# A change to a kernel

A Trainium2 kernel in raw Bass. Each change is traced through the code before it is run; then its result is given, and at the end why.

## The inputs

From the reference program:

~~~python
kernel_name = 'mk_adaln_d1_jaxref_r4_969ac7'
_drawn_inputs = setup_inputs
def setup_inputs(seed: int=0):
    np.random.seed(seed)
    _w = jnp.asarray
    def _L0_attn_setup():
        import jax, jax.numpy as jnp
        import numpy as np
        HIDDEN = 512
        NUM_HEADS = 16
        HEAD_DIM = HIDDEN // NUM_HEADS
        RANK = 64
        BATCH = 1
        SEQ = 512
        key = jax.random.key(seed)
        k1, k2, k3, k4, k5 = jax.random.split(key, 5)
        s_in = 0.02
        return {'hidden_states': jax.random.normal(k1, (BATCH, SEQ, HIDDEN), jnp.float32), 'Wq': jax.random.normal(k2, (RANK, HIDDEN), jnp.float32) * s_in, 'Wk': jax.random.normal(k3, (RANK, HIDDEN), jnp.float32) * s_in, 'Wv': jax.random.normal(k4, (HIDDEN, HIDDEN), jnp.float32) * s_in, 'Wo': jax.random.normal(k5, (HIDDEN, HIDDEN), jnp.float32) * s_in}
    _L0_attn_in = _L0_attn_setup()
    def _L0_ffn_setup():
        import math
        import jax, jax.numpy as jnp
        import numpy as np
        DIM = 512
        RANK = 8
        B, T = (4, 1024)
        def _orthogonal(key, n):
            a = jax.random.normal(key, (n, n), dtype=jnp.float32)
            q, r = jnp.linalg.qr(a)
            q = q * jnp.sign(jnp.diagonal(r))[None, :]
            return q
        key = jax.random.key(seed)
        kx, kf = jax.random.split(key)
        x = jax.random.normal(kx, (B, T, DIM), dtype=jnp.float32)
        fkeys = jax.random.split(kf, RANK)
        factors = jnp.stack([_orthogonal(fkeys[r], DIM) * (r + 1) ** (-0.5) for r in range(RANK)])
        bias = jnp.zeros((DIM,), dtype=jnp.float32)
        return {'x': x, 'factors': factors, 'bias': bias}
    _L0_ffn_in = _L0_ffn_setup()
    _L0_c = _w((lambda *s: np.random.randn(*s).astype(np.float32) * 0.05)(4, 512))
    _L0_wmod = _w((lambda *s: np.random.randn(*s).astype(np.float32) * 0.05)(512, 6 * 512) * 512 ** (-0.5))
    _d = {'L0_attn_hidden_states': _L0_attn_in['hidden_states'], 'L0_attn_Wq': _L0_attn_in['Wq'], 'L0_attn_Wk': _L0_attn_in['Wk'], 'L0_attn_Wv': _L0_attn_in['Wv'], 'L0_attn_Wo': _L0_attn_in['Wo'], 'L0_ffn_factors': _L0_ffn_in['factors'], 'L0_ffn_bias': _L0_ffn_in['bias'], 'L0_c': _L0_c, 'L0_wmod': _L0_wmod}
    _x0 = _d['L0_attn_hidden_states']
    _d['L0_attn_hidden_states'] = jax.random.normal(jax.random.fold_in(jax.random.key(seed), 1), (4, 1024, 512), dtype=_x0.dtype)
    del _x0
    return _d
def setup_inputs(seed=0):
    import zlib
    import numpy as np
    out = dict(_drawn_inputs(seed))
    spreads = {'L0_ffn_bias': (0.0, 0.877)}
    factors = {'L0_attn_Wq': 7.96, 'L0_attn_Wk': 7.449, 'L0_attn_Wv': 7.243, 'L0_attn_Wo': 7.234}
    for name, (base, spread) in spreads.items():
        noise = np.random.default_rng([zlib.crc32(name.encode()), seed]).standard_normal(out[name].shape)
        drawn = base * np.exp(spread * noise) if base else spread * noise
        out[name] = jnp.asarray(drawn.astype(out[name].dtype))
    for name, factor in factors.items():
        out[name] = (out[name] * factor).astype(out[name].dtype)
    return out
~~~

## The kernel

This version passes the check below. Parts that the changes do not touch are left out, as marked.

~~~python
from contextlib import ExitStack
import concourse.bass as bass
from concourse import mybir
F32 = mybir.dt.float32
F32R = mybir.dt.float32r
ACT = mybir.ActivationFunctionType
ALU = mybir.AluOpType
AX_X = mybir.AxisListType.X
P = 128
EPS = 1e-5
GATE_STEPS = 4
GATE_FLOOR = 0.25
SA, CA, GA, SB, CB, GB = range(6)
def adaln_block(nc, x, wqk_t, wv, wo_t, factors, bias, c_t, wmod, out):
    tokens, D = x.shape
    B = c_t.shape[1] // (D // P)
    C = D // P
    TB = tokens // B // P
    T = tokens // P
    PAIRS, PB = T // 2, TB // 2
    KEYS = TB * P
    R = wqk_t.shape[1] // 2
    NF = factors.shape[0]
    HALF = TB // 2
    NS = 3
    FSCALE = 1.0 / float(NF) ** 0.5
    assert (P, D, R, C, TB, B) == (128, 512, 64, 4, 8, 4) and KEYS == 2 * D
    x_pairs = x.rearrange("(g u p) d -> g p u d", u=2, p=P)
    out_pairs = out.rearrange("(g u p) d -> g p u d", u=2, p=P)
    gate_rows = nc.dram_tensor("gate_rows", [2, B, D], F32, kind="Internal").ap()
    with ExitStack() as ctx:
        def sb(name, shape, dt=F32, stack=ctx):
            return stack.enter_context(nc.sbuf_tensor(name, shape, dt))
        def bank(name, columns=D):
            return ctx.enter_context(nc.psum_tensor(name, [P, columns], F32))
        def sem(name):
            return ctx.enter_context(nc.semaphore(name))
        ident = sb("ident", [P, P])
        c_sb = sb("c_sb", [P, C, B])
        silu_den = sb("silu_den", [P, C, B])
        silu_c = sb("silu_c", [P, C, B])
        mod_t = sb("mod_t", [P, B, 4, C])
# ... lines 43 to 56 left out
        bias_bc = sb("bias_bc", [P, D])
        wvo_hi = sb("wvo_hi", [P, C, D], F32R)
        wvo_lo = sb("wvo_lo", [P, C, D], F32R)
        wqk_hi = sb("wqk_hi", [P, C, 2 * R], F32R)
# ... lines 61 to 66 left out
        qk_lo = sb("qk_lo", [P, PB, 2 * P], F32R)
        k_both = sb("k_both", [P, 2 * PB, 2 * P], F32R)
        gates = sb("gates", [P, 2, B, D])
        mod_rows = gates[0:B].rearrange("b a c d -> b (a c) d")
        with ExitStack() as setup:
            sb("under_x", [P, 2 * TB, D], F32, setup)
            sb("under_v_hi", [P, TB, D], F32, setup)
# ... lines 74 to 77 left out
            wqk_raw = sb("wqk_raw", [P, C, 2 * R], F32, setup)
# ... lines 79 to 82 left out
            f_stage = sb("f_stage", [P, NS, 2, D], F32, setup)
            sb("under_sum", [P, TB + C, D], F32, setup)
            f_sum = sb("f_sum", [P, C, D], F32, setup)
        wmod_sb = [wmod_0, wmod_1, wmod_2]
# ... lines 87 to 102 left out
        ps_s = bank("ps_s", KEYS)
        ps_t = [bank("ps_t0"), bank("ps_t1")]
        ps_v = bank("ps_v")
        ps_o = bank("ps_o")
        ps_y = bank("ps_y")
        ps_qk = bank("ps_qk")
        mod_banks = [ps_s[:, 0:D], ps_s[:, D:], ps_o[:], ps_y[:], ps_o[:], ps_y[:]]
        row_of = [0, 1, 2, 4, 5, 6]
        wvo_banks = [ps_v, ps_o, ps_y, ps_qk]
        c_loaded, wqk_loaded, bias_loaded, f0_loaded = (
            sem(n) for n in ("c_loaded", "wqk_loaded", "bias_loaded", "f0_loaded"))
        wmod_loaded = [[sem(f"wmod_loaded{i}_{k}") for k in range(C)] for i in range(3)]
        wv_loaded = [sem(f"wv_loaded{k}") for k in range(C)]
        wo_loaded = [sem(f"wo_loaded{k}") for k in range(C)]
        stage_loaded = [sem(f"stage_loaded{i}") for i in range(NS)]
# ... lines 118 to 120 left out
        gate_stored = [sem("ga_stored"), sem("gb_stored")]
        gate_loaded = [sem("ga_loaded"), sem("gb_loaded")]
        consts_set = sem("consts_set")
        ident_set = sem("ident_set")
        silu_exp, silu_steps = sem("silu_exp"), sem("silu_steps")
        mod_acc = sem("mod_acc")
        rows_done = sem("rows_done")
        mod_tps = sem("mod_tps")
        mod_t_done = sem("mod_t_done")
        wvo_acc, wvo_hi_done, wvo_lo_done = sem("wvo_acc"), sem("wvo_hi_done"), sem("wvo_lo_done")
        wqk_hi_done, wqk_lo_done = sem("wqk_hi_done"), sem("wqk_lo_done")
        f_added, f_hi_done, f_lo_done = sem("f_added"), sem("f_hi_done"), sem("f_lo_done")
        sp_passed, dve_passed, pool_passed = sem("sp_passed"), sem("dve_passed"), sem("pool_passed")
# ... lines 134 to 150 left out
        def wait(eng, semaphore, value):
            if not isinstance(value, int) or value > 0:
                eng.wait_ge(semaphore, value)
        def wait_alone(eng, passed, semaphore, value):
            eng.wait_ge(semaphore, value)
            eng.sem_inc(passed, 1)
        def batch_of(pair):
            return (pair >> 2) & (B - 1)
        def full(ap):
            return ap.bitcast(F32)
        block = ctx.enter_context(nc.Block())
        @block.sync
        def _(sp):
            def load_x(pair):
                if not isinstance(pair, int) or pair > 0:
                    wait_alone(sp, sp_passed, x_loaded, pair * 16)
                slot = (pair & (2 * PB - 1)) * 2
                sp.dma_start(x_ring[:, bass.ds(slot, 2), :], x_pairs[pair]).then_inc(x_loaded, 16)
            def store_pair(pair):
                wait_alone(sp, sp_passed, y_done, 2 * pair + 2)
                if not isinstance(pair, int) or pair > 0:
                    wait_alone(sp, sp_passed, y_stored, pair * 16)
                slot = (pair & (2 * PB - 1)) * 2
                sp.dma_start(out_pairs[pair], x_ring[:, bass.ds(slot, 2), :]).then_inc(y_stored, 16)
            def load_rows(to, source, k, loaded):
                sp.dma_start(to[:, k, :], source[P * k:P * (k + 1), :]).then_inc(loaded[k], 16)
            def load_wmod(i):
                for k in range(C):
                    load_rows(wmod_sb[i], wmod[:, 2 * D * i:2 * D * (i + 1)], k, wmod_loaded[i])
            def spread_gate(i, vector):
                sp.dma_start(gate_rows[i], mod_rows[:, row_of[vector], :]).then_inc(gate_stored[i], 16)
                sp.wait_ge(gate_stored[i], 16)
                sp.dma_start(gates[:, i].rearrange("p b d -> p (b d)"), gate_rows[i].rearrange(
                    "b d -> (b d)").partition_broadcast(P)).then_inc(gate_loaded[i], 16)
            sp.dma_start(c_sb[:].rearrange("p c b -> p (c b)"), c_t).then_inc(c_loaded, 16)
            load_wmod(0)
            load_x(0)
            sp.dma_start(wqk_raw[:], wqk_t.rearrange("(c p) n -> p c n", p=P)).then_inc(wqk_loaded, 16)
            for k in range(C):
                load_rows(wv_raw, wv, k, wv_loaded)
                load_rows(wo_raw, wo_t, k, wo_loaded)
            load_x(1)
            load_wmod(1)
            load_x(2)
            load_x(3)
            load_wmod(2)
            sp.dma_start(bias_bc[:], bias.partition_broadcast(P)).then_inc(bias_loaded, 16)
            load_x(4)
            load_x(5)
            sp.wait_ge(mod_acc, SB + 1)
            sp.dma_start(f_sum[:], factors[0].rearrange("(c p) n -> p c n", p=P)).then_inc(f0_loaded, 16)
            for i in range(2 * (NF - 1)):
                if i == NS:
                    sp.wait_ge(rows_done, 2 + GATE_STEPS)
                    sp.wait_ge(mod_tps, 1)
                    spread_gate(0, GA)
                wait(sp, f_added, i - NS + 1)
                src = factors[1 + i // 2].rearrange("(h c p) n -> h p c n", h=2, p=P)[i % 2]
                sp.dma_start(f_stage[:, i % NS], src).then_inc(stage_loaded[i % NS], 16)
            load_x(6)
            load_x(7)
            sp.wait_ge(rows_done, 4 + 2 * GATE_STEPS)
            sp.wait_ge(mod_tps, 2)
            spread_gate(1, GB)
            def turn_over(pair):
                store_pair(pair)
                wait_alone(sp, sp_passed, y_stored, pair * 16 + 16)
                load_x(pair + 2 * PB)
            turn_over(0)
# ... lines 220 to 230 left out
        def _(pe):
            def three(acc, a, b, first, last):
                (a_hi, a_lo), (b_hi, b_lo) = a, b
                nc.tensor.matmul(acc, a_hi, b_lo, start=first, stop=False)
                nc.tensor.matmul(acc, a_lo, b_hi, start=False, stop=False)
                return nc.tensor.matmul(acc, a_hi, b_hi, start=False, stop=last)
            def transposes(acc, source, n, base=0):
                for i in range(n):
                    last = nc.tensor.transpose(acc[:, P * i:P * (i + 1)],
                                               source[:, P * (base + i):P * (base + i + 1)], ident[:])
                return last
            def modulation(v):
                for k in range(C):
                    pe.wait_ge(wmod_loaded[v // 2][k], 16)
                    last = nc.tensor.matmul(mod_banks[v][0:B, :], silu_c[:, k, :],
                                            wmod_sb[v // 2][:, k, D * (v % 2):D * (v % 2 + 1)],
                                            start=(k == 0), stop=(k == C - 1))
                last.then_inc(mod_acc, 1)
            def modulation_columns(vectors):
                for i, v in enumerate(vectors):
                    for k in range(C):
                        at = (i * C + k) * B
                        last = nc.tensor.transpose(ps_t[0][:, at:at + B], mod_rows[:, row_of[v], P * k:P * (k + 1)],
                                                   ident[0:B, 0:B])
                last.then_inc(mod_tps, 1)
            def transpose_x(q):
                pe.wait_ge(xn_done, q + 1)
                wait(pe, h_f_done, q)
                transposes(ps_t[1], xn, C).then_inc(xt_ps, 1)
            def project_values(q, u):
                pe.wait_ge(h_lo_done, q + 1)
                wait(pe, v_lo_done, q)
                for k in range(C):
                    h = [part[:, k, P * u:P * (u + 1)] for part in (h_hi, h_lo)]
                    last = three(ps_v[:], h, (wvo_hi[:, k, :], wvo_lo[:, k, :]), k == 0, k == C - 1)
                last.then_inc(v_acc, 1)
            def project_qk(pair):
                wait(pe, qk_lo_done, pair)
                for k in range(C):
                    last = three(ps_qk[:, 0:2 * P], (wqk_hi[:, k, :], wqk_lo[:, k, :]),
                                 (h_hi[:, k, :], h_lo[:, k, :]), k == 0, k == C - 1)
                last.then_inc(qk_acc, 1)
            def scores(t, u, pair):
                pe.wait_ge(qs_hi_done, pair + 1)
                pe.wait_ge(qs_lo_done, pair + 1)
                pe.wait_ge(k_hi_done, (pair >> 2) * PB + PB)
                pe.wait_ge(k_lo_done, (pair >> 2) * PB + PB)
                wait(pe, exp_done, t)
                first = ((pair >> 2) & 1) * PB
                for n in range(2):
                    keys = k_both[:, bass.ds(first + 2 * n, 2), :]
                    acc = ps_s[:, D * n:D * (n + 1)]
                    nc.tensor.matmul(acc, qs_lo[:, P * u:P * (u + 1)], keys, start=True, stop=False)
                    last = nc.tensor.matmul(acc, qs_hi[:, P * u:P * (u + 1)], keys, start=False, stop=True)
                last.then_inc(s_acc, 1)
# ... lines 286 to 297 left out
            def attend(t, g, between=None):
# ... lines 299 to 301 left out
                for j in range(TB):
# ... lines 303 to 307 left out
                    last = three(ps_o[:], (pt_hi[:, j, :], pt_lo[:, j, :]), v, j == 0, j == TB - 1)
                last.then_inc(o_acc, 1)
            def feed_forward(t):
                pe.wait_ge(h2_lo_done, t + 1)
                wait(pe, ffn_done, t)
                for k in range(C):
                    last = three(ps_y[:], (h2_hi[:, k, :], h2_lo[:, k, :]),
                                 (f_hi[:, k, :], f_lo[:, k, :]), k == 0, k == C - 1)
                last.then_inc(y_acc, 1)
            def prep_pair(pair):
                for u in range(2):
                    if u:
                        pe.wait_ge(h_lo_done, 2 * pair + 2)
                        project_qk(pair)
                    transpose_x(2 * pair + u + 1)
                    project_values(2 * pair + u, u)
            def step(g, u, prep=True, next_x=True, following=True, older=2):
                t = 2 * g + u
                transpose_probs(t, prep)
                if older == 2:
# ... lines 328 to 335 left out
                if next_x:
                    pe.wait_ge(pt_lo_done, 2 * t + 2)
                    transpose_x(t + TB + 1)
                attend(t, g, t - 1 if older else None)
            pe.wait_ge(silu_steps, 3)
            modulation(SA)
            modulation(CA)
            pe.wait_ge(ident_set, 2)
            transpose_x(0)
            pe.wait_ge(rows_done, 2)
            modulation_columns((SA, CA))
            for k in range(C):
                pe.wait_ge(wv_loaded[k], 16)
                pe.wait_ge(wo_loaded[k], 16)
                for m in range(C):
                    last = nc.tensor.matmul(wvo_banks[m][:], wv_raw[:, k, P * m:P * (m + 1)], wo_raw[:, k, :],
                                            start=(k == 0), stop=(k == C - 1))
                    if k == C - 1:
                        last.then_inc(wvo_acc, 1)
            pe.wait_ge(wqk_lo_done, 1)
            pe.wait_ge(wvo_lo_done, C)
            prep_pair(0)
            modulation(GA)
            modulation(SB)
            with pe.Fori(1, PB) as pair:
                prep_pair(pair)
            scores(0, 0, 0)
            pe.wait_ge(rows_done, 3 + GATE_STEPS)
            modulation(CB)
            modulation(GB)
            pe.wait_ge(mod_t_done, 2)
            pe.wait_ge(rows_done, 4 + GATE_STEPS)
            modulation_columns((SB, CB))
            pe.wait_ge(mod_t_done, 4)
            pe.wait_ge(rows_done, 4 + 2 * GATE_STEPS)
            step(0, 0, older=0)
            step(0, 1, older=1)
            pe.wait_ge(f_hi_done, C)
            pe.wait_ge(f_lo_done, C)
            with pe.Fori(1, PAIRS - PB - 1) as g:
                for u in range(2):
                    step(g, u)
# ... lines 378 to 389 left out
        def _(act):
            def rounded(to, source):
                return nc.scalar.activation(to, source, ACT.Identity)
# ... lines 393 to 397 left out
            def normalize_x(q, u):
                act.wait_ge(nmr1_done, q + 1)
                wait(act, xt_ps, q)
                nc.scalar.activation(xn[:], x_ring[:, q & (2 * TB - 1), :], ACT.Identity,
                                     scale=rstd1[:, u:u + 1], bias=nmr1[:, u:u + 1]).then_inc(xn_done, 1)
            def modulate_x(q, b):
                act.wait_ge(xt_ps, q + 1)
                wait(act, h_lo_done, q)
                modulate(h_f, ps_t[1], b, 0).then_inc(h_f_done, 1)
            def values(q):
                act.wait_ge(v_acc, q + 1)
                rounded(v_hi[:, q & (2 * TB - 1), :], ps_v[:]).then_inc(v_hi_done, 1)
            def qk(pair):
                act.wait_ge(qk_acc, pair + 1)
                rounded(qk_hi[:, pair & (PB - 1), :], ps_qk[:, 0:2 * P]).then_inc(qk_hi_done, 1)
                rounded(k_both[0:R, pair & (2 * PB - 1), :], ps_qk[R:2 * R, 0:2 * P]).then_inc(k_hi_done, 1)
            def pair_q(pair):
                act.wait_ge(qk_hi_done, pair + 1)
                wait(act, s_acc, 2 * pair)
                source = full(qk_hi[0:R, pair & (PB - 1), :])
                rounded(qs_hi[0:R, :], source)
                rounded(qs_hi[R:2 * R, :], source).then_inc(qs_hi_done, 1)
            def exponentials(t, u):
                act.wait_ge(max_done, t + 1)
                nc.scalar.activation(probs[:], ps_s[:], ACT.Exp, bias=negmax[:, u:u + 1],
                                     accum_out=rowsum[:, u:u + 1]).then_inc(exp_done, 1)
# ... lines 424 to 453 left out
                    modulate_x1(t - 1, batch_of(g - 1 + u))
                if next_norm:
                    normalize_x(t + TB + 2, u)
            def prep_pair(pair):
                for u in range(2):
                    q = 2 * pair + u
                    if u:
                        qk(pair)
                    modulate_x(q + 1, batch_of(pair + u))
                    normalize_x(q + 2, u)
                    values(q)
            act.wait_ge(c_loaded, 16)
            nc.scalar.activation(silu_den[:], c_sb[:], ACT.Exp, scale=-1.0).then_inc(silu_exp, 1)
            normalize_x(0, 0)
            act.wait_ge(wqk_loaded, 16)
            rounded(wqk_hi[:], wqk_raw[:]).then_inc(wqk_hi_done, 1)
            act.wait_ge(mod_t_done, 2)
            modulate_x(0, 0)
            normalize_x(1, 1)
            for m in range(C):
                act.wait_ge(wvo_acc, m + 1)
                rounded(wvo_hi[:, m, :], wvo_banks[m][:]).then_inc(wvo_hi_done, 1)
            prep_pair(0)
            with act.Fori(1, PB) as pair:
                prep_pair(pair)
            pair_q(0)
            exponentials(0, 0)
            step(0, 0, older=0)
            act.wait_ge(f_added, 2 * (NF - 1))
            for k in range(C):
                rounded(f_hi[:, k, :], f_sum[:, k, :]).then_inc(f_hi_done, 1)
            act.wait_ge(mod_t_done, 4)
            step(0, 1, older=1)
            with act.Fori(1, PAIRS - PB - 1) as g:
                for u in range(2):
                    step(g, u)
# ... lines 490 to 499 left out
        def _(dve):
            def rest(to, whole, hi):
                return nc.vector.tensor_tensor(to, whole, full(hi), ALU.subtract)
            def x_stats(q, u):
                nc.vector.bn_stats(stats1[:, u, :], x_ring[:, q & (2 * TB - 1), :]).then_inc(stats1_done, 1)
                wait_alone(dve, dve_passed, stats1_done, q + 1)
                nc.vector.bn_aggr(mv1[:, u, :], stats1[:, u, :]).then_inc(mv1_done, 1)
            def h_parts(q, pair, u):
                dve.wait_ge(h_f_done, q + 1)
                wait(dve, qk_acc, pair)
                here = slice(P * u, P * (u + 1))
                nc.vector.tensor_copy(h_hi[:, :, here], h_f[:]).then_inc(h_hi_done, 1)
                dve.wait_ge(h_hi_done, q + 1)
                rest(h_lo[:, :, here], h_f[:], h_hi[:, :, here]).then_inc(h_lo_done, 1)
            def values(q):
                dve.wait_ge(v_hi_done, q + 1)
                slot = q & (2 * TB - 1)
                rest(v_lo[:, slot, :], ps_v[:], v_hi[:, slot, :]).then_inc(v_lo_done, 1)
            def qk(pair):
                dve.wait_ge(qk_hi_done, pair + 1)
                slot = pair & (PB - 1)
                dve.wait_ge(k_hi_done, pair + 1)
                rest(qk_lo[:, slot, :], ps_qk[:, 0:2 * P], qk_hi[:, slot, :]).then_inc(qk_lo_done, 1)
                dve.wait_ge(qk_lo_done, pair + 1)
                nc.vector.tensor_copy(k_both[R:2 * R, pair & (2 * PB - 1), :],
                                      full(qk_lo[R:2 * R, slot, :])).then_inc(k_lo_done, 1)
            def pair_q(pair):
                dve.wait_ge(qk_lo_done, pair + 1)
                wait(dve, s_acc, 2 * pair)
                source = full(qk_lo[0:R, pair & (PB - 1), :])
                nc.vector.tensor_copy(qs_lo[0:R, :], source)
                nc.vector.tensor_copy(qs_lo[R:2 * R, :], source).then_inc(qs_lo_done, 1)
            def row_max(t, u):
                dve.wait_ge(s_acc, t + 1)
                nc.vector.tensor_reduce(negmax[:, u:u + 1], ps_s[:], AX_X, ALU.max,
                                        negate=True).then_inc(max_done, 1)
# ... lines 536 to 556 left out
            def x1_stats(t, u):
                tile = x_ring[:, t & (2 * TB - 1), :]
                wait_alone(dve, dve_passed, x1_done, t + 1)
                nc.vector.bn_stats(stats2[:, u, :], tile).then_inc(stats2_done, 1)
                wait_alone(dve, dve_passed, stats2_done, t + 1)
                nc.vector.bn_aggr(mv2[:, u, :], stats2[:, u, :]).then_inc(mv2_done, 1)
            def ffn_out(t):
                dve.wait_ge(y_acc, t + 1)
                wait(dve, y_done, t)
                nc.vector.scalar_tensor_tensor(out=ffn[:], in0=ps_y[:], scalar=FSCALE, in1=bias_bc[:],
                                               op0=ALU.mult, op1=ALU.add).then_inc(ffn_done, 1)
            def step(g, u, prep=True, next_x=True, next_norm=True, following=True, older=2, last_pair=False):
                t = 2 * g + u
                probs_rest(t, 0)
                if older:
# ... lines 572 to 588 left out
                    h_parts(t + TB + 1, g + u + PB, 1 - u)
                if older:
                    h2_parts(t - 1)
                add_attention(t, u, batch_of(g))
            def prep_pair(pair):
                for u in range(2):
                    q = 2 * pair + u
                    if u:
                        qk(pair)
                    if u == 0:
                        wait_alone(dve, dve_passed, x_loaded, 16 * (pair + 2))
                    x_stats(q + 2, u)
                    h_parts(q + 1, pair + u, 1 - u)
                    values(q)
            nc.vector.memset(minus_half[:], -0.5).then_inc(consts_set, 1)
            dve.wait_ge(silu_exp, 1)
            nc.vector.tensor_scalar(silu_den[:], silu_den[:], 1.0, None, ALU.add).then_inc(silu_steps, 1)
            dve.wait_ge(silu_steps, 1)
            nc.vector.reciprocal(silu_den[:], silu_den[:]).then_inc(silu_steps, 1)
            dve.wait_ge(silu_steps, 2)
            nc.vector.tensor_tensor(silu_c[:], c_sb[:], silu_den[:], ALU.mult).then_inc(silu_steps, 1)
            dve.wait_ge(x_loaded, 16)
            x_stats(0, 0)
            x_stats(1, 1)
            rows = [0]
            def row(v):
                dve.wait_ge(mod_acc, v + 1)
                nc.vector.tensor_copy(mod_rows[:, row_of[v], :], mod_banks[v][0:B, :]).then_inc(rows_done, 1)
                rows[0] += 1
            def gate_row(v):
                dve.wait_ge(mod_acc, v + 1)
                acc, gate, sign = mod_banks[v][0:B, :], mod_rows[:, row_of[v], :], mod_rows[:, row_of[v] + 1, :]
                nc.vector.tensor_scalar(sign, acc, 0.0, 2.0, ALU.is_ge, ALU.mult).then_inc(rows_done, 1)
                dve.wait_ge(rows_done, rows[0] + 1)
                nc.vector.tensor_scalar(sign, sign, -1.0, None, ALU.add).then_inc(rows_done, 1)
                dve.wait_ge(rows_done, rows[0] + 2)
                nc.vector.tensor_tensor(gate, acc, sign, ALU.mult).then_inc(rows_done, 1)
                dve.wait_ge(rows_done, rows[0] + 3)
                nc.vector.scalar_tensor_tensor(out=gate, in0=gate, scalar=GATE_FLOOR, in1=sign,
                                               op0=ALU.max, op1=ALU.mult).then_inc(rows_done, 1)
                rows[0] += GATE_STEPS
            def columns(n):
                dve.wait_ge(mod_tps, n + 1)
                for i in range(2):
                    source = ps_t[0][:, i * C * B:(i + 1) * C * B].rearrange("p (c b) -> p b c", b=B)
                    nc.vector.tensor_scalar(mod_t[:, :, 2 * n + i, :], source, float(i), None,
                                            ALU.add).then_inc(mod_t_done, 1)
            row(SA)
            row(CA)
            columns(0)
            dve.wait_ge(wqk_hi_done, 1)
            rest(wqk_lo[:], wqk_raw[:], wqk_hi[:]).then_inc(wqk_lo_done, 1)
            h_parts(0, 0, 0)
            for m in range(C):
                dve.wait_ge(wvo_hi_done, m + 1)
                rest(wvo_lo[:, m, :], wvo_banks[m][:], wvo_hi[:, m, :]).then_inc(wvo_lo_done, 1)
            prep_pair(0)
            gate_row(GA)
            row(SB)
            with dve.Fori(1, PB) as pair:
                prep_pair(pair)
            pair_q(0)
            row_max(0, 0)
            row(CB)
            columns(1)
            gate_row(GB)
            dve.wait_ge(gate_loaded[0], 16)
            dve.wait_ge(bias_loaded, 16)
            step(0, 0, older=0)
            for k in range(C):
                dve.wait_ge(f_hi_done, k + 1)
                rest(f_lo[:, k, :], f_sum[:, k, :], f_hi[:, k, :]).then_inc(f_lo_done, 1)
            step(0, 1, older=1)
            with dve.Fori(1, PAIRS - PB - 1) as g:
                for u in range(2):
                    step(g, u)
# ... lines 665 to 676 left out
        def _(pool):
            def inverse_std(count, u, mv, ve, rstd, nmr, mv_done, ve_done, rstd_done, nmr_done):
# ... lines 679 to 684 left out
                nc.gpsimd.tensor_scalar(nmr[:, one], mv[:, u, 0:1], rstd[:, one], -1.0,
                                        ALU.mult, ALU.mult).then_inc(nmr_done, 1)
            def of_x(q, u):
                inverse_std(q + 1, u, mv1, ve1, rstd1, nmr1, mv1_done, ve1_done, rstd1_done, nmr1_done)
            def of_x1(t, u):
                inverse_std(t + 1, u, mv2, ve2, rstd2, nmr2, mv2_done, ve2_done, rstd2_done, nmr2_done)
            def result(t, b):
                wait_alone(pool, pool_passed, ffn_done, t + 1)
                nc.gpsimd.tensor_tensor(ffn[:], ffn[:], gates[:, 1, b, :], ALU.mult).then_inc(gated_done, 1)
                wait_alone(pool, pool_passed, gated_done, t + 1)
                tile = x_ring[:, t & (2 * TB - 1), :]
                nc.gpsimd.tensor_tensor(tile, ffn[:], tile, ALU.add).then_inc(y_done, 1)
            def step(g, u, next_norm=True, older=2):
                t = 2 * g + u
                if older == 2:
                    result(t - 2, batch_of(g - 1))
                if next_norm:
                    of_x(t + TB + 2, u)
                of_x1(t, u)
            nc.gpsimd.memset(ident[:], 0.0).then_inc(ident_set, 1)
            pool.wait_ge(ident_set, 1)
            nc.gpsimd.affine_select(out=ident[:], in_=ident[:], compare_op=ALU.not_equal, fill=1.0, base=0,
                                    pattern=[[-1, P]], channel_multiplier=1).then_inc(ident_set, 1)
            pool.wait_ge(consts_set, 1)
            of_x(0, 0)
            of_x(1, 1)
            def add_factor(i):
                pool.wait_ge(f0_loaded, 16)
                pool.wait_ge(stage_loaded[i % NS], 16 * (i // NS + 1))
                wait(pool, f_added, i - 1)
                half = f_sum[:, 2 * (i % 2):2 * (i % 2) + 2, :]
                nc.gpsimd.tensor_tensor(half, half, f_stage[:, i % NS], ALU.add).then_inc(f_added, 1)
            added = 0
            for q in range(2, TB + 2):
                of_x(q, q % 2)
                for _ in range((0, 0, 2, 2, 2, 2, 3, 3)[q - 2]):
                    add_factor(added)
                    added += 1
            step(0, 0, older=0)
            step(0, 1, older=1)
            pool.wait_ge(gate_loaded[1], 16)
            with pool.Fori(1, PAIRS - PB - 1) as g:
                for u in range(2):
# ... lines 728 to 733 left out
_NAMES = ["x", "wqk_t", "wv", "wo_t", "factors", "bias", "c_t", "wmod"]
def kernel(L0_attn_hidden_states, L0_attn_Wq, L0_attn_Wk, L0_attn_Wv, L0_attn_Wo, L0_ffn_factors,
# ... lines 736 to 754 left out
    for name, a in zip(_NAMES, laid_out):
        arrays[f"in_{name}"] = np.ascontiguousarray(a)
        args.append(nc.dram_tensor(f"in_{name}", a.shape, mybir.dt.from_np(a.dtype), kind="ExternalInput").ap())
    args.append(nc.dram_tensor("result", (batch * seq, dim), F32, kind="ExternalOutput").ap())
# ... lines 759 to 762 left out
~~~

## The check

Each version is built for the chip and then run in the instruction-level simulator with its race detector on. The run must end, and the outputs must be finite and agree with the reference within bounds. A version can fail by a data race, a semaphore race, a deadlock, NaN or inf, wrong values, a read of memory that it has not written, or a refusal by the build. The simulator fills memory that was never written with NaN and refuses most reads of bytes that still belong to an earlier tile.

## Change 1, to the kernel above

~~~diff
--- before.py
+++ after.py
@@ -8,7 +8,6 @@
 AX_X = mybir.AxisListType.X
 P = 128
 EPS = 1e-5
-GATE_STEPS = 4
 GATE_FLOOR = 0.25
 SA, CA, GA, SB, CB, GB = range(6)
 def adaln_block(nc, x, wqk_t, wv, wo_t, factors, bias, c_t, wmod, out):
@@ -23,6 +22,7 @@
     NF = factors.shape[0]
     HALF = TB // 2
     NS = 3
+    POOL_ADDS = 10
     FSCALE = 1.0 / float(NF) ** 0.5
     assert (P, D, R, C, TB, B) == (128, 512, 64, 4, 8, 4) and KEYS == 2 * D
     x_pairs = x.rearrange("(g u p) d -> g p u d", u=2, p=P)
@@ -67,7 +67,9 @@
         qk_lo = sb("qk_lo", [P, PB, 2 * P], F32R)
         k_both = sb("k_both", [P, 2 * PB, 2 * P], F32R)
         gates = sb("gates", [P, 2, B, D])
-        mod_rows = gates[0:B].rearrange("b a c d -> b (a c) d")
+        gate_row = [gates[0:B, 1, i, :] for i in range(2)]
+        gate_cols = sb("gate_cols", [P, 2, C * B])
+        gate_sign = sb("gate_sign", [P, 2, C * B])
         with ExitStack() as setup:
             sb("under_x", [P, 2 * TB, D], F32, setup)
             sb("under_v_hi", [P, TB, D], F32, setup)
@@ -106,8 +108,8 @@
         ps_o = bank("ps_o")
         ps_y = bank("ps_y")
         ps_qk = bank("ps_qk")
-        mod_banks = [ps_s[:, 0:D], ps_s[:, D:], ps_o[:], ps_y[:], ps_o[:], ps_y[:]]
-        row_of = [0, 1, 2, 4, 5, 6]
+        mod_cols = [b[:, at:at + C * B] for b in (ps_s[:, 0:D], ps_s[:, D:], ps_y[:]) for at in (0, C * B)]
+        gate_banks = [ps_o, ps_y]
         wvo_banks = [ps_v, ps_o, ps_y, ps_qk]
         c_loaded, wqk_loaded, bias_loaded, f0_loaded = (
             sem(n) for n in ("c_loaded", "wqk_loaded", "bias_loaded", "f0_loaded"))
@@ -124,9 +126,10 @@
         ident_set = sem("ident_set")
         silu_exp, silu_steps = sem("silu_exp"), sem("silu_steps")
         mod_acc = sem("mod_acc")
-        rows_done = sem("rows_done")
-        mod_tps = sem("mod_tps")
         mod_t_done = sem("mod_t_done")
+        gate_steps = [sem("ga_steps"), sem("gb_steps")]
+        gate_tps = [sem("ga_tps"), sem("gb_tps")]
+        gate_row_done = [sem("ga_row_done"), sem("gb_row_done")]
         wvo_acc, wvo_hi_done, wvo_lo_done = sem("wvo_acc"), sem("wvo_hi_done"), sem("wvo_lo_done")
         wqk_hi_done, wqk_lo_done = sem("wqk_hi_done"), sem("wqk_lo_done")
         f_added, f_hi_done, f_lo_done = sem("f_added"), sem("f_hi_done"), sem("f_lo_done")
@@ -177,41 +180,45 @@
             def load_wmod(i):
                 for k in range(C):
                     load_rows(wmod_sb[i], wmod[:, 2 * D * i:2 * D * (i + 1)], k, wmod_loaded[i])
-            def spread_gate(i, vector):
-                sp.dma_start(gate_rows[i], mod_rows[:, row_of[vector], :]).then_inc(gate_stored[i], 16)
+            def spread_gate(i):
+                sp.wait_ge(gate_row_done[i], 1)
+                sp.dma_start(gate_rows[i], gate_row[i]).then_inc(gate_stored[i], 16)
                 sp.wait_ge(gate_stored[i], 16)
                 sp.dma_start(gates[:, i].rearrange("p b d -> p (b d)"), gate_rows[i].rearrange(
                     "b d -> (b d)").partition_broadcast(P)).then_inc(gate_loaded[i], 16)
-            sp.dma_start(c_sb[:].rearrange("p c b -> p (c b)"), c_t).then_inc(c_loaded, 16)
-            load_wmod(0)
-            load_x(0)
-            sp.dma_start(wqk_raw[:], wqk_t.rearrange("(c p) n -> p c n", p=P)).then_inc(wqk_loaded, 16)
-            for k in range(C):
+            def load_v_and_o(k):
                 load_rows(wv_raw, wv, k, wv_loaded)
                 load_rows(wo_raw, wo_t, k, wo_loaded)
+            def load_factor(i):
+                wait(sp, f_added, i - NS + 1)
+                src = factors[1 + i // 2].rearrange("(h c p) n -> h p c n", h=2, p=P)[i % 2]
+                sp.dma_start(f_stage[:, i % NS], src).then_inc(stage_loaded[i % NS], 16)
+            sp.dma_start(c_sb[:].rearrange("p c b -> p (c b)"), c_t).then_inc(c_loaded, 16)
+            load_v_and_o(0)
+            load_v_and_o(1)
+            load_x(0)
+            load_v_and_o(2)
+            load_wmod(0)
+            load_v_and_o(3)
+            sp.dma_start(wqk_raw[:], wqk_t.rearrange("(c p) n -> p c n", p=P)).then_inc(wqk_loaded, 16)
             load_x(1)
             load_wmod(1)
             load_x(2)
+            load_wmod(2)
             load_x(3)
-            load_wmod(2)
-            sp.dma_start(bias_bc[:], bias.partition_broadcast(P)).then_inc(bias_loaded, 16)
-            load_x(4)
-            load_x(5)
             sp.wait_ge(mod_acc, SB + 1)
             sp.dma_start(f_sum[:], factors[0].rearrange("(c p) n -> p c n", p=P)).then_inc(f0_loaded, 16)
-            for i in range(2 * (NF - 1)):
-                if i == NS:
-                    sp.wait_ge(rows_done, 2 + GATE_STEPS)
-                    sp.wait_ge(mod_tps, 1)
-                    spread_gate(0, GA)
-                wait(sp, f_added, i - NS + 1)
-                src = factors[1 + i // 2].rearrange("(h c p) n -> h p c n", h=2, p=P)[i % 2]
-                sp.dma_start(f_stage[:, i % NS], src).then_inc(stage_loaded[i % NS], 16)
+            load_x(4)
+            for i in range(4):
+                load_factor(i)
+            spread_gate(0)
+            load_x(5)
+            sp.dma_start(bias_bc[:], bias.partition_broadcast(P)).then_inc(bias_loaded, 16)
+            for i in range(4, 2 * (NF - 1)):
+                load_factor(i)
             load_x(6)
+            spread_gate(1)
             load_x(7)
-            sp.wait_ge(rows_done, 4 + 2 * GATE_STEPS)
-            sp.wait_ge(mod_tps, 2)
-            spread_gate(1, GB)
             def turn_over(pair):
                 store_pair(pair)
                 wait_alone(sp, sp_passed, y_stored, pair * 16 + 16)
@@ -240,19 +247,20 @@
                                                source[:, P * (base + i):P * (base + i + 1)], ident[:])
                 return last
             def modulation(v):
+                for m in range(C):
+                    for k in range(C):
+                        pe.wait_ge(wmod_loaded[v // 2][k], 16)
+                        at = D * (v % 2) + P * m
+                        last = nc.tensor.matmul(mod_cols[v][:, B * m:B * (m + 1)],
+                                                wmod_sb[v // 2][:, k, at:at + P], silu_c[:, k, :],
+                                                start=(k == 0), stop=(k == C - 1))
+                last.then_inc(mod_acc, 1)
+            def transpose_gate(i):
+                pe.wait_ge(gate_steps[i], 4)
                 for k in range(C):
-                    pe.wait_ge(wmod_loaded[v // 2][k], 16)
-                    last = nc.tensor.matmul(mod_banks[v][0:B, :], silu_c[:, k, :],
-                                            wmod_sb[v // 2][:, k, D * (v % 2):D * (v % 2 + 1)],
-                                            start=(k == 0), stop=(k == C - 1))
-                last.then_inc(mod_acc, 1)
-            def modulation_columns(vectors):
-                for i, v in enumerate(vectors):
-                    for k in range(C):
-                        at = (i * C + k) * B
-                        last = nc.tensor.transpose(ps_t[0][:, at:at + B], mod_rows[:, row_of[v], P * k:P * (k + 1)],
-                                                   ident[0:B, 0:B])
-                last.then_inc(mod_tps, 1)
+                    last = nc.tensor.transpose(gate_banks[i][0:B, P * k:P * (k + 1)],
+                                               gate_cols[:, i, B * k:B * (k + 1)], ident[:])
+                last.then_inc(gate_tps[i], 1)
             def transpose_x(q):
                 pe.wait_ge(xn_done, q + 1)
                 wait(pe, h_f_done, q)
@@ -261,6 +269,8 @@
                 pe.wait_ge(h_lo_done, q + 1)
                 wait(pe, v_lo_done, q)
                 for k in range(C):
+                    if isinstance(q, int) and q == 0:
+                        pe.wait_ge(wvo_lo_done, k + 1)
                     h = [part[:, k, P * u:P * (u + 1)] for part in (h_hi, h_lo)]
                     last = three(ps_v[:], h, (wvo_hi[:, k, :], wvo_lo[:, k, :]), k == 0, k == C - 1)
                 last.then_inc(v_acc, 1)
@@ -308,20 +318,25 @@
                     last = three(ps_o[:], (pt_hi[:, j, :], pt_lo[:, j, :]), v, j == 0, j == TB - 1)
                 last.then_inc(o_acc, 1)
             def feed_forward(t):
+                pe.wait_ge(f_lo_done, C)
                 pe.wait_ge(h2_lo_done, t + 1)
                 wait(pe, ffn_done, t)
                 for k in range(C):
                     last = three(ps_y[:], (h2_hi[:, k, :], h2_lo[:, k, :]),
                                  (f_hi[:, k, :], f_lo[:, k, :]), k == 0, k == C - 1)
                 last.then_inc(y_acc, 1)
-            def prep_pair(pair):
+            def prep_pair(pair, first_scores=False):
                 for u in range(2):
                     if u:
                         pe.wait_ge(h_lo_done, 2 * pair + 2)
                         project_qk(pair)
                     transpose_x(2 * pair + u + 1)
+                    if u and first_scores:
+                        modulation(CB)
+                        modulation(GB)
+                        scores(0, 0, 0)
                     project_values(2 * pair + u, u)
-            def step(g, u, prep=True, next_x=True, following=True, older=2):
+            def step(g, u, prep=True, next_x=True, following=True, older=2, aside=None):
                 t = 2 * g + u
                 transpose_probs(t, prep)
                 if older == 2:
@@ -336,15 +351,10 @@
                 if next_x:
                     pe.wait_ge(pt_lo_done, 2 * t + 2)
                     transpose_x(t + TB + 1)
+                if aside is not None:
+                    aside()
                 attend(t, g, t - 1 if older else None)
-            pe.wait_ge(silu_steps, 3)
-            modulation(SA)
-            modulation(CA)
-            pe.wait_ge(ident_set, 2)
-            transpose_x(0)
-            pe.wait_ge(rows_done, 2)
-            modulation_columns((SA, CA))
-            for k in range(C):
+            def project_weights(k):
                 pe.wait_ge(wv_loaded[k], 16)
                 pe.wait_ge(wo_loaded[k], 16)
                 for m in range(C):
@@ -352,26 +362,28 @@
                                             start=(k == 0), stop=(k == C - 1))
                     if k == C - 1:
                         last.then_inc(wvo_acc, 1)
+            for k in range(C - 1):
+                project_weights(k)
+            pe.wait_ge(ident_set, 2)
+            transpose_x(0)
+            pe.wait_ge(silu_steps, 3)
+            modulation(SA)
+            modulation(CA)
+            project_weights(C - 1)
             pe.wait_ge(wqk_lo_done, 1)
-            pe.wait_ge(wvo_lo_done, C)
             prep_pair(0)
             modulation(GA)
             modulation(SB)
-            with pe.Fori(1, PB) as pair:
+            prep_pair(1)
+            transpose_gate(0)
+            with pe.Fori(2, PB - 1) as pair:
                 prep_pair(pair)
-            scores(0, 0, 0)
-            pe.wait_ge(rows_done, 3 + GATE_STEPS)
-            modulation(CB)
-            modulation(GB)
-            pe.wait_ge(mod_t_done, 2)
-            pe.wait_ge(rows_done, 4 + GATE_STEPS)
-            modulation_columns((SB, CB))
-            pe.wait_ge(mod_t_done, 4)
-            pe.wait_ge(rows_done, 4 + 2 * GATE_STEPS)
-            step(0, 0, older=0)
+            pe.wait_ge(mod_t_done, 3)
+            prep_pair(PB - 1, first_scores=True)
+            pe.wait_ge(gate_row_done[0], 1)
+            step(0, 0, older=0, aside=lambda: transpose_gate(1))
             step(0, 1, older=1)
-            pe.wait_ge(f_hi_done, C)
-            pe.wait_ge(f_lo_done, C)
+            pe.wait_ge(gate_row_done[1], 1)
             with pe.Fori(1, PAIRS - PB - 1) as g:
                 for u in range(2):
                     step(g, u)
@@ -454,36 +466,39 @@
                     modulate_x1(t - 1, batch_of(g - 1 + u))
                 if next_norm:
                     normalize_x(t + TB + 2, u)
-            def prep_pair(pair):
+            def prep_pair(pair, first_scores=False):
                 for u in range(2):
                     q = 2 * pair + u
                     if u:
                         qk(pair)
+                        if first_scores:
+                            pair_q(0)
                     modulate_x(q + 1, batch_of(pair + u))
                     normalize_x(q + 2, u)
+                    if u and first_scores:
+                        exponentials(0, 0)
                     values(q)
             act.wait_ge(c_loaded, 16)
             nc.scalar.activation(silu_den[:], c_sb[:], ACT.Exp, scale=-1.0).then_inc(silu_exp, 1)
             normalize_x(0, 0)
-            act.wait_ge(wqk_loaded, 16)
-            rounded(wqk_hi[:], wqk_raw[:]).then_inc(wqk_hi_done, 1)
             act.wait_ge(mod_t_done, 2)
             modulate_x(0, 0)
             normalize_x(1, 1)
+            act.wait_ge(wqk_loaded, 16)
+            rounded(wqk_hi[:], wqk_raw[:]).then_inc(wqk_hi_done, 1)
             for m in range(C):
                 act.wait_ge(wvo_acc, m + 1)
                 rounded(wvo_hi[:, m, :], wvo_banks[m][:]).then_inc(wvo_hi_done, 1)
             prep_pair(0)
-            with act.Fori(1, PB) as pair:
+            with act.Fori(1, PB - 1) as pair:
                 prep_pair(pair)
-            pair_q(0)
-            exponentials(0, 0)
+            prep_pair(PB - 1, first_scores=True)
             step(0, 0, older=0)
+            act.wait_ge(mod_t_done, 4)
+            step(0, 1, older=1)
             act.wait_ge(f_added, 2 * (NF - 1))
             for k in range(C):
                 rounded(f_hi[:, k, :], f_sum[:, k, :]).then_inc(f_hi_done, 1)
-            act.wait_ge(mod_t_done, 4)
-            step(0, 1, older=1)
             with act.Fori(1, PAIRS - PB - 1) as g:
                 for u in range(2):
                     step(g, u)
@@ -565,7 +580,8 @@
                 wait(dve, y_done, t)
                 nc.vector.scalar_tensor_tensor(out=ffn[:], in0=ps_y[:], scalar=FSCALE, in1=bias_bc[:],
                                                op0=ALU.mult, op1=ALU.add).then_inc(ffn_done, 1)
-            def step(g, u, prep=True, next_x=True, next_norm=True, following=True, older=2, last_pair=False):
+            def step(g, u, prep=True, next_x=True, next_norm=True, following=True, older=2, last_pair=False,
+                     aside=None):
                 t = 2 * g + u
                 probs_rest(t, 0)
                 if older:
@@ -589,15 +605,23 @@
                     h_parts(t + TB + 1, g + u + PB, 1 - u)
                 if older:
                     h2_parts(t - 1)
+                if aside is not None:
+                    aside()
                 add_attention(t, u, batch_of(g))
-            def prep_pair(pair):
+            def prep_pair(pair, first_scores=False):
                 for u in range(2):
                     q = 2 * pair + u
                     if u:
                         qk(pair)
+                        if first_scores:
+                            pair_q(0)
                     if u == 0:
                         wait_alone(dve, dve_passed, x_loaded, 16 * (pair + 2))
                     x_stats(q + 2, u)
+                    if u and first_scores:
+                        columns(CB, 3, 1.0)
+                        gate_columns(1, GB)
+                        row_max(0, 0)
                     h_parts(q + 1, pair + u, 1 - u)
                     values(q)
             nc.vector.memset(minus_half[:], -0.5).then_inc(consts_set, 1)
@@ -610,32 +634,31 @@
             dve.wait_ge(x_loaded, 16)
             x_stats(0, 0)
             x_stats(1, 1)
-            rows = [0]
-            def row(v):
-                dve.wait_ge(mod_acc, v + 1)
-                nc.vector.tensor_copy(mod_rows[:, row_of[v], :], mod_banks[v][0:B, :]).then_inc(rows_done, 1)
-                rows[0] += 1
-            def gate_row(v):
-                dve.wait_ge(mod_acc, v + 1)
-                acc, gate, sign = mod_banks[v][0:B, :], mod_rows[:, row_of[v], :], mod_rows[:, row_of[v] + 1, :]
-                nc.vector.tensor_scalar(sign, acc, 0.0, 2.0, ALU.is_ge, ALU.mult).then_inc(rows_done, 1)
-                dve.wait_ge(rows_done, rows[0] + 1)
-                nc.vector.tensor_scalar(sign, sign, -1.0, None, ALU.add).then_inc(rows_done, 1)
-                dve.wait_ge(rows_done, rows[0] + 2)
-                nc.vector.tensor_tensor(gate, acc, sign, ALU.mult).then_inc(rows_done, 1)
-                dve.wait_ge(rows_done, rows[0] + 3)
+            def columns(v, at, plus):
+                dve.wait_ge(mod_acc, v // 2 * 2 + 2)
+                nc.vector.tensor_scalar(mod_t[:, :, at, :], mod_cols[v].rearrange("p (c b) -> p b c", b=B),
+                                        plus, None, ALU.add).then_inc(mod_t_done, 1)
+            def gate_columns(i, v):
+                dve.wait_ge(mod_acc, v // 2 * 2 + 2)
+                gate, sign, steps = gate_cols[:, i, :], gate_sign[:, i, :], gate_steps[i]
+                nc.vector.tensor_scalar(sign, mod_cols[v], 0.0, 2.0, ALU.is_ge, ALU.mult).then_inc(steps, 1)
+                dve.wait_ge(steps, 1)
+                nc.vector.tensor_scalar(sign, sign, -1.0, None, ALU.add).then_inc(steps, 1)
+                dve.wait_ge(steps, 2)
+                nc.vector.tensor_tensor(gate, mod_cols[v], sign, ALU.mult).then_inc(steps, 1)
+                dve.wait_ge(steps, 3)
                 nc.vector.scalar_tensor_tensor(out=gate, in0=gate, scalar=GATE_FLOOR, in1=sign,
-                                               op0=ALU.max, op1=ALU.mult).then_inc(rows_done, 1)
-                rows[0] += GATE_STEPS
-            def columns(n):
-                dve.wait_ge(mod_tps, n + 1)
-                for i in range(2):
-                    source = ps_t[0][:, i * C * B:(i + 1) * C * B].rearrange("p (c b) -> p b c", b=B)
-                    nc.vector.tensor_scalar(mod_t[:, :, 2 * n + i, :], source, float(i), None,
-                                            ALU.add).then_inc(mod_t_done, 1)
-            row(SA)
-            row(CA)
-            columns(0)
+                                               op0=ALU.max, op1=ALU.mult).then_inc(steps, 1)
+            def gate_to_row(i):
+                dve.wait_ge(gate_tps[i], 1)
+                nc.vector.tensor_copy(gate_row[i], gate_banks[i][0:B, :]).then_inc(gate_row_done[i], 1)
+            def add_factor(i):
+                dve.wait_ge(stage_loaded[i % NS], 16 * (i // NS + 1))
+                dve.wait_ge(f_added, i)
+                half = f_sum[:, 2 * (i % 2):2 * (i % 2) + 2, :]
+                nc.vector.tensor_tensor(half, half, f_stage[:, i % NS], ALU.add).then_inc(f_added, 1)
+            columns(SA, 0, 0.0)
+            columns(CA, 1, 1.0)
             dve.wait_ge(wqk_hi_done, 1)
             rest(wqk_lo[:], wqk_raw[:], wqk_hi[:]).then_inc(wqk_lo_done, 1)
             h_parts(0, 0, 0)
@@ -643,22 +666,22 @@
                 dve.wait_ge(wvo_hi_done, m + 1)
                 rest(wvo_lo[:, m, :], wvo_banks[m][:], wvo_hi[:, m, :]).then_inc(wvo_lo_done, 1)
             prep_pair(0)
-            gate_row(GA)
-            row(SB)
-            with dve.Fori(1, PB) as pair:
+            gate_columns(0, GA)
+            columns(SB, 2, 0.0)
+            prep_pair(1)
+            gate_to_row(0)
+            with dve.Fori(2, PB - 1) as pair:
                 prep_pair(pair)
-            pair_q(0)
-            row_max(0, 0)
-            row(CB)
-            columns(1)
-            gate_row(GB)
+            prep_pair(PB - 1, first_scores=True)
             dve.wait_ge(gate_loaded[0], 16)
             dve.wait_ge(bias_loaded, 16)
-            step(0, 0, older=0)
+            step(0, 0, older=0, aside=lambda: gate_to_row(1))
+            step(0, 1, older=1)
+            for i in range(POOL_ADDS, 2 * (NF - 1)):
+                add_factor(i)
             for k in range(C):
                 dve.wait_ge(f_hi_done, k + 1)
                 rest(f_lo[:, k, :], f_sum[:, k, :], f_hi[:, k, :]).then_inc(f_lo_done, 1)
-            step(0, 1, older=1)
             with dve.Fori(1, PAIRS - PB - 1) as g:
                 for u in range(2):
                     step(g, u)
@@ -694,10 +717,9 @@
                 wait_alone(pool, pool_passed, gated_done, t + 1)
                 tile = x_ring[:, t & (2 * TB - 1), :]
                 nc.gpsimd.tensor_tensor(tile, ffn[:], tile, ALU.add).then_inc(y_done, 1)
-            def step(g, u, next_norm=True, older=2):
+            def step(g, u, next_norm=True):
                 t = 2 * g + u
-                if older == 2:
-                    result(t - 2, batch_of(g - 1))
+                result(t - 2, batch_of(g - 1))
                 if next_norm:
                     of_x(t + TB + 2, u)
                 of_x1(t, u)
@@ -714,14 +736,20 @@
                 wait(pool, f_added, i - 1)
                 half = f_sum[:, 2 * (i % 2):2 * (i % 2) + 2, :]
                 nc.gpsimd.tensor_tensor(half, half, f_stage[:, i % NS], ALU.add).then_inc(f_added, 1)
-            added = 0
+            added = [0]
+            def add_factors(n):
+                for _ in range(n):
+                    add_factor(added[0])
+                    added[0] += 1
             for q in range(2, TB + 2):
                 of_x(q, q % 2)
-                for _ in range((0, 0, 2, 2, 2, 2, 3, 3)[q - 2]):
-                    add_factor(added)
-                    added += 1
-            step(0, 0, older=0)
-            step(0, 1, older=1)
+                add_factors((0, 0, 0, 0, 1, 1, 1, 1)[q - 2])
+            of_x(TB + 2, 0)
+            add_factors(3)
+            of_x1(0, 0)
+            of_x(TB + 3, 1)
+            add_factors(POOL_ADDS - added[0])
+            of_x1(1, 1)
             pool.wait_ge(gate_loaded[1], 16)
             with pool.Fori(1, PAIRS - PB - 1) as g:
                 for u in range(2):
~~~

### Trace

1. Hunks in order.
 - Constants: GATE_STEPS goes, POOL_ADDS = 10 arrives.
 - SBUF: mod_rows gives way to gate_row[i] = gates[0:4,1,i,:]; gate_cols and gate_sign are new, [P,2,16] each (128 bytes per partition each).
 - PSUM: mod_cols puts SA, CA in ps_s bank 0, GA, SB in ps_s bank 1 and CB, GB in ps_y, 16 columns each; gate_banks = ps_o, ps_y.
 - Semaphores: rows_done and mod_tps go; gate_steps, gate_tps and gate_row_done arrive in pairs.
 - SP: loads reordered, spread_gate waits gate_row_done, factor loads split 4 and 10.
 - PE: modulation yields columns; transpose_gate is new; project_values(0) waits wvo_lo_done per k; feed_forward waits f_lo_done; first scores move into prep_pair(3).
 - ACT: wqk rounding later, first exponentials inside prep_pair(3), f_hi after step(0,1).
 - DVE: columns, gate_columns, gate_to_row and add_factor 10..13; f_lo after step(0,1).
 - Pool: ten adds, spread out.

2. Shapes of modulation. lhsT is wmod_sb[...][:, k, at:at+P], [128,128]; rhs is silu_c[:,k,:], [128,4]; out is [128,4] at column 4m. For v=3 (SB), m=3: at = 512+384 = 896, inside 1024. Column 4m+b of partition p holds d = 128m+p of batch b, and "p (c b) -> p b c" fits mod_t[:, :, at, :]. Offsets 0.0, 1.0, 0.0, 1.0 at indices 0..3 match the removed float(i).

3. Do the 16-column groups spoil each other? Each `start=(k == 0)` clears the has_written bits of the whole bank. The Trainium skill says that only bits are cleared, not data, so only a group still open would suffer. The m loop is outer, so every group ends before the next starts. Closed.

4. Bank conflicts. columns and gate_columns wait `mod_acc, v // 2 * 2 + 2`: 2, 4, 6, so both vectors of a bank are complete before DVE reads it. GA writes ps_s bank 1 while SA and CA are read in bank 0. scores(0,0,0) overwrites both: PE has waited gate_steps[0] >= 4 in transpose_gate(0) and `mod_t_done, 3`. Those cover every DVE read of ps_s.

5. wvo banks. Accumulation over k is now broken between k=2 and k=3 by transpose_x(0) (ps_t[1]) and SA, CA (ps_s); neither is ps_v, ps_o, ps_y or ps_qk. project_values(0,0) writes ps_v, wvo bank 0: at k=0 it waits wvo_lo_done 1, whose DVE read follows wvo_hi_done 1. By k=3 all four banks are free, before project_qk(0) writes ps_qk. transpose_x(1) comes earlier but uses ps_t[1].

6. Gate transposes. in [128,4], ident [128,128], out [4,128] at columns 128k: legal, and element [b, 128k+p] is right. ps_o is free after wvo_lo_done 4; gate_to_row(0) reads it, and PE waits gate_row_done[0] before step(0,0), ahead of attend's `ps_o`. In ps_y, transpose_gate(1) waits gate_steps[1] >= 4, and columns(CB) was issued before those steps on DVE. Is issue order enough there? The Trainium skill describes the Vector queue as strict FIFO and the next operation starting only once the pipe empties, apart from same-engine read-after-write; the read of CB is also three DVE semaphore waits older than the last step. feed_forward's ps_y comes after `gate_row_done[1]`.

7. Gate arithmetic. sign, sign-1, acc*sign, max then mult, with waits 1, 2, 3 between. Each has at most one PSUM input. PE reads gate_cols after step 4.

8. gates memory. gate_row[0] and [1] lie in gates[:,1]. spread_gate(0) overwrites only gates[:,0]. spread_gate(1) overwrites gates[:,1] after gate_stored[1] and, on SP, after gate_stored[0] too. DVE's write of row 1 is ordered by gate_row_done[1]. Pool waits gate_loaded[1] before result.

9. SP order, for a cycle.
 - mod_acc 4 needs prep_pair(0) only: x_loaded 32.
 - load_factor(3) needs f_added 1: Pool's first add follows of_x(6), from DVE prep_pair(2), x_loaded 64 = pairs 0..3, already issued.
 - spread_gate(0) needs prep_pair(1).
 - load_factor(4), (5), (6) need f_added 2, 3, 4, after of_x(7), (8), (9); x_stats(8) needs x_loaded 80, load_x(4) issued.
 - DVE's gate_loaded[0] and bias_loaded are issued before load_factor(4).
 - load_factor(7) needs f_added 5, after of_x(10) in step(0,0); pair 5 is loaded.

10. The later adds. Pool: 4 adds, then 3 (f_added 7), of_x1(0), of_x(11), then 3 (10), then of_x1(1). Add 9's load needs f_added 7, met. load 10 needs 8, load 12 needs 10, load 13 needs 11, from DVE add 10 after step(0,1). load_x(6) follows; tile 12 is first wanted in step(1,0). Could of_x1(1) block DVE's adds? From Pool they need only f_added 10, whose adds are issued before it, and the stage loads do not wait for it. No cycle.

11. Two engines now increment f_added. Can a wait be met by either? DVE's first waits f_added >= 10, all of Pool's, and Pool's largest wait is 8. SP's 11 and ACT's 14 can only be DVE's. stage_loaded: load i waits for add i-3, so one DMA per semaphore is in flight. DVE add 10 uses half 0 after Pool's adds complete; f0_loaded is implied.

12. prep_pair(3, first_scores). PE: project_qk(3), transpose_x(8), CB, GB, scores, project_values(7). ACT: qk(3), pair_q(0), modulate_x(8), normalize_x(9), exponentials, values(7). DVE: qk(3), pair_q(0), x_stats(9), columns(CB), gate_columns, row_max, h_parts(8), values(7). scores need k_hi_done 4, k_lo_done 4, qs 1: all issued ahead of any wait on s_acc. normalize_x(9) needs of_x(9), after x_stats(9) and Pool add 2, whose stage is loaded. h_parts(8) waits qk_acc 4 and writes half 0, while project_values(7,1) reads half 1. No cycle.

13. step(0,0) asides. PE's transpose_gate(1) follows transpose_x(9); DVE's h_parts(9) needs that transpose, then gate_to_row(1). Consistent. feed_forward's f_lo_done wait replaces the removed block; step(0,1) had to run before those waits earlier too.

14. Overlays. Do later f_stage and f_sum uses hit a buffer placed over them? under_sum is 12 slots and f_sum 4, which is the size of a 16-slot value ring; if v_lo lies there, f_sum covers slots 12..15, first written at t=4, after f_lo. What lies over f_stage is left out (lines 87 to 102), and step(0,1) now precedes DVE's last adds, where ACT formerly waited f_added 14 first. This cannot be settled from the printed lines. wmod_2 is finished before the first exponentials, sooner than before.

15. ACT's reordering: normalize_x(1) waits xt_ps 1, wqk_hi precedes wvo_hi, and DVE's columns come before its wqk_hi_done wait. No cycle.

16. Weighing: no fault is shown by the printed lines. The riskiest visible new access is DVE's add into f_sum beside Pool's, closed by `dve.wait_ge(f_added, i)`. The remaining doubt is the unseen placement over f_stage, which would show as a data race. The forecast is a pass.

Verdict before the run: it passes the check (chance of passing: 75 in 100).

### Result

The version passed the check.

## Why change 1 passed

A near version failed with a data race:

~~~text
PsumBankConflict: PSUM bank conflict (core 0): DVE READ(ps_s) and the earlier PE WRITE(ps_s) both use PSUM bank 0, partitions 0-31, and nothing orders them: the earlier instruction is PE instruction #41 and engine DVE is only synchronized with PE instructions through #32.
Prior Instruction I-311 :  PE Matmult wait:S[wmod_loaded0_0]>=16 out=[dt.float32@ps_s_set+24:[[1024, 128], [1, 4]]] in=[dt.float32@silu_c_set:[[16, 128], [1, 4]], dt.float32@wmod_0_set+768:[[4096, 128], [1, 128]]] start_tensor_calc=True stop_tensor_calc=False tile_size=(128, 128) tile_position=(0, 0) 
[cut]
~~~

From that version to this one (the hunks that bear on the fault; 8 others are left out):

~~~diff
--- before.py
+++ after.py
@@ -109,5 +109,5 @@
         ps_y = bank("ps_y")
         ps_qk = bank("ps_qk")
-        mod_cols = [(ps_s if v < CB else ps_y)[:, v * C * B:(v + 1) * C * B] for v in range(6)]
+        mod_cols = [b[:, at:at + C * B] for b in (ps_s[:, 0:D], ps_s[:, D:], ps_y[:]) for at in (0, C * B)]
         gate_banks = [ps_o, ps_y]
         wvo_banks = [ps_v, ps_o, ps_y, ps_qk]
@@ -635,9 +636,9 @@
             x_stats(1, 1)
             def columns(v, at, plus):
-                dve.wait_ge(mod_acc, v + 1)
+                dve.wait_ge(mod_acc, v // 2 * 2 + 2)
                 nc.vector.tensor_scalar(mod_t[:, :, at, :], mod_cols[v].rearrange("p (c b) -> p b c", b=B),
                                         plus, None, ALU.add).then_inc(mod_t_done, 1)
             def gate_columns(i, v):
-                dve.wait_ge(mod_acc, v + 1)
+                dve.wait_ge(mod_acc, v // 2 * 2 + 2)
                 gate, sign, steps = gate_cols[:, i, :], gate_sign[:, i, :], gate_steps[i]
                 nc.vector.tensor_scalar(sign, mod_cols[v], 0.0, 2.0, ALU.is_ge, ALU.mult).then_inc(steps, 1)
~~~

The riskiest place is DVE reading modulation columns while PE still fills the same PSUM bank. `mod_cols` puts SA and CA in ps_s bank 0, GA and SB in bank 1, CB and GB in ps_y. PE issues each pair back to back, so SA's completion alone does not free its bank. `dve.wait_ge(mod_acc, v // 2 * 2 + 2)` holds the first reader of each pair until both vectors are done (2, 4, 6).

The near version waited `mod_acc, v + 1`, so `columns(SA)` could start at 1. The message shows PE writing `ps_s_set+24` from `wmod_0_set+768`: 768 = 512 + 256 and 24 = 16 + 8, so CA, m=2. Twelve weight matmuls, four transposes and SA's sixteen matmuls make 32, the last PE instruction DVE is synchronized with; CA's m=2, k=0 is #41. The DVE instruction is not shown; it is likely `columns(SA)`.

The deciding rule is the Trainium skill's PSUM page: guard by bank and quadrant, not by address, since disjoint columns still collide. The message applies it. The wait closes the reported pair; the bank move puts GA and SB in bank 1, and that layout alone with the old wait would still leave SA and CA together (not run).

On a chip. No chip run of this version is shown, and a pass in the simulator leaves that open.

The trace in hindsight. The forecast was right. Step 4 decided it: it set the waits 2, 4, 6 against each shared bank, which is the near version's fault.

Step 4's "GA writes ps_s bank 1 while SA and CA are read in bank 0" is true of the banks but wrong if read as the same time: PE reaches GA after `prep_pair(0)`, whose h_lo_done wait follows mod_t_done 2, so both reads have ended. Step 9 is wrong in "needs prep_pair(0) only": `modulation(GA)` and `modulation(SB)` also wait for wmod_loaded[1], loads issued earlier.

Step 6 overstates the pipe rule: the Vector page also says that a next operation that is not held starts earlier.

Steps 13 and 14 rested on left-out lines, step 14 on a guessed value ring. The pass settles, for the simulator, the f_stage overlay doubt and step 6's ordering of the CB read.

To carry over. When several matmul results are packed into one PSUM bank and another engine reads them, check that each read waits for the last write PE issues to that bank in that burst, not only for the columns it reads.
